# A change to a kernel

A Trainium2 kernel in raw Bass. Each change is traced through the code before it is run; then its result is given, and at the end why.

## The inputs

From the reference program:

~~~python
kernel_name = 'mk_prb_d1_jaxref_r8_17d8d5'
_drawn_inputs = setup_inputs
def setup_inputs(seed: int=0):
    np.random.seed(seed)
    _w = jnp.asarray
    def _L0_attn_setup():
        import jax, jax.numpy as jnp
        import numpy as np
        D_MODEL = 128
        NUM_HEADS = 16
        D_HEAD = 64
        N_CTX = 256
        BATCH = 4
        NEG_INF = -10000000000.0
        key = jax.random.key(seed)
        k1, k2, k3, k4, k5 = jax.random.split(key, 5)
        s = 1.0 / np.sqrt(D_MODEL).astype(np.float32)
        x = jax.random.normal(k1, (BATCH, N_CTX, D_MODEL), dtype=jnp.float32)
        W_K = jax.random.normal(k2, (NUM_HEADS, D_HEAD, D_MODEL), dtype=jnp.float32) * s
        W_Q = jax.random.normal(k3, (NUM_HEADS, D_HEAD, D_MODEL), dtype=jnp.float32) * s
        W_V = jax.random.normal(k4, (NUM_HEADS, D_HEAD, D_MODEL), dtype=jnp.float32) * s
        W_O = jax.random.normal(k5, (D_MODEL, NUM_HEADS * D_HEAD), dtype=jnp.float32) * s
        return {'x': x, 'W_K': W_K, 'W_Q': W_Q, 'W_V': W_V, 'W_O': W_O}
    _L0_attn_in = _L0_attn_setup()
    def _L0_ffn_setup():
        import jax, jax.numpy as jnp
        import numpy as np
        NUM_EXPERTS_TOTAL = 9
        TOP_K = 2
        key = jax.random.key(seed)
        k0, k1, k2, k3, k4 = jax.random.split(key, 5)
        B, S, H, I = (2, 256, 128, 352)
        E = NUM_EXPERTS_TOTAL
        x = jax.random.normal(k0, (B, S, H), dtype=jnp.float32)
        Wr = jax.random.normal(k1, (H, E), dtype=jnp.float32) * 0.02
        Wg = jax.random.normal(k2, (E, H, I), dtype=jnp.float32) * 0.02
        Wu = jax.random.normal(k3, (E, H, I), dtype=jnp.float32) * 0.02
        Wd = jax.random.normal(k4, (E, I, H), dtype=jnp.float32) * 0.02
        return {'x': x, 'Wr': Wr, 'Wg': Wg, 'Wu': Wu, 'Wd': Wd}
    _L0_ffn_in = _L0_ffn_setup()
    _d = {'L0_attn_x': _L0_attn_in['x'], 'L0_attn_W_K': _L0_attn_in['W_K'], 'L0_attn_W_Q': _L0_attn_in['W_Q'], 'L0_attn_W_V': _L0_attn_in['W_V'], 'L0_attn_W_O': _L0_attn_in['W_O'], 'L0_ffn_Wr': _L0_ffn_in['Wr'], 'L0_ffn_Wg': _L0_ffn_in['Wg'], 'L0_ffn_Wu': _L0_ffn_in['Wu'], 'L0_ffn_Wd': _L0_ffn_in['Wd']}
    _x0 = _d['L0_attn_x']
    _d['L0_attn_x'] = jax.random.normal(jax.random.fold_in(jax.random.key(seed), 1), (2, 1024, 128), dtype=_x0.dtype)
    del _x0
    return _d
def setup_inputs(seed=0):
    import zlib
    import numpy as np
    out = dict(_drawn_inputs(seed))
    spreads = {}
    factors = {'L0_ffn_Wr': 8.0, 'L0_ffn_Wg': 8.0, 'L0_ffn_Wu': 8.0, 'L0_ffn_Wd': 8.0}
    for name, (base, spread) in spreads.items():
        noise = np.random.default_rng([zlib.crc32(name.encode()), seed]).standard_normal(out[name].shape)
        drawn = base * np.exp(spread * noise) if base else spread * noise
        out[name] = jnp.asarray(drawn.astype(out[name].dtype))
    for name, factor in factors.items():
        out[name] = (out[name] * factor).astype(out[name].dtype)
    return out
~~~

## The kernel

This version passes the check below. Parts that the changes do not touch are left out, as marked.

~~~python
from contextlib import ExitStack
import concourse.bass as bass
from concourse import mybir
ALU = mybir.AluOpType
ACT = mybir.ActivationFunctionType
AX_X = mybir.AxisListType.X
F32 = mybir.dt.float32
F32R = mybir.dt.float32r
BF16 = mybir.dt.bfloat16
F16 = mybir.dt.float16
I32 = mybir.dt.int32
P = 128
# ... lines 13 to 26 left out
):
    BATCH, S, D = x.shape
    HEADS, DH, _ = W_K.shape
    E, _, I = Wg.shape
    T = BATCH * S
    TT = T // P
    QT = S // P
    BLK = 512
# ... lines 35 to 38 left out
    MT = -(-I // P)
    IP = MT * P
    ILAST = I - (MT - 1) * P
    assert D == P and 2 * DH == P and BATCH == 2 and S == 1024 and MT == 3 and E % 3 == 0
    x_tiles = x.rearrange("b (t p) d -> p (b t) d", p=P)
    out_tiles = out.rearrange("b (t p) d -> p (b t) d", p=P)
    w_pairs = [w.rearrange("(a two) h d -> a (two h) d", two=2) for w in (W_Q, W_K, W_V)]
    SUBS = (2 * T + E * (P - 1)) // P
    xn_dram = nc.dram_tensor("xn_dram", [T, D], F32).ap()
    y_dram = nc.dram_tensor("y_dram", [SUBS * P, D], F32).ap()
    def wait(eng, sem, value):
        if value > 0:
            eng.wait_ge(sem, value)
    with ExitStack() as ctx:
        def sb(name, shape, dt=F32, stack=None):
            return (stack or ctx).enter_context(nc.sbuf_tensor(name, shape, dt))
        def psum(name, shape):
            return ctx.enter_context(nc.psum_tensor(name, shape, F32))
        def sem(name):
            return ctx.enter_context(nc.semaphore(name))
        ps_big = psum("ps_big", [P, 2, 2 * BLK])
        ps_mid = psum("ps_mid", [P, 2, BLK])
        ps_z = psum("ps_z", [P, BLK])
        ps_misc = psum("ps_misc", [P, BLK])
        xT_hi = sb("xT_hi", [P, T], F32R)
        xT_lo = sb("xT_lo", [P, T], F32R)
        res = sb("res", [P, TT, D])
        early = ExitStack()
        xT = sb("xT", [P, T], stack=early)
        early.close()
        early = ExitStack()
        row_hot = sb("row_hot", [P, P, 2 * TT], F16, early)
        early.close()
# ... lines 72 to 75 left out
        eps_col = sb("eps_col", [P, 1])
        unused = sb("unused", [P, 3])
        raw_qkv = sb("raw_qkv", [P, 3, D])
        raw_o = sb("raw_o", [P, P])
        early = ExitStack()
# ... lines 81 to 86 stand in the diff
        def q_stack(b):
            return [sb(f"q_st{b}{h}", [P, S], F32R) for h in range(2)]
        def k_stack(b):
            return [sb(f"k_st{b}{h}", [P, 2, S], F32R) for h in range(2)]
        def v_stack(b):
            return sb(f"v_st{b}", [P, QT, 2, 2, DH], F32R)
        w_hi = sb("w_hi", [P, 3, P], F32R)
        w_lo = sb("w_lo", [P, 3, P], F32R)
        q_parts = sb("q_parts", [P, 2, S], F32R)
        k_parts = sb("k_parts", [P, 2, S], F32R)
        early = ExitStack()
        xn = sb("xn", [P, TT, D], stack=early)
# ... lines 99 to 104 stand in the diff
        v_st = [v_stack(0)]
        early = ExitStack()
        raw_gu = [sb(f"raw_gu{j}", [P, 2, I], stack=early) for j in range(5)]
        raw_d = [sb(f"raw_d{j}", [P, MT, D], stack=early) for j in range(5)]
        early.close()
# ... lines 110 to 113 left out
        moe = ExitStack()
        stats = sb("stats", [P, TT, 6], stack=moe)
        meanvar = sb("meanvar", [P, TT, 2], stack=moe)
        std = sb("std", [P, TT], stack=moe)
        rstd = sb("rstd", [P, TT], stack=moe)
        wr_sb = sb("wr_sb", [P, E], stack=moe)
        rank = sb("rank", [P, TT, E], stack=moe)
        logit = sb("logit", [P, TT, E], stack=moe)
        prob = sb("prob", [P, TT, E], stack=moe)
        left = sb("left", [P, TT, E], stack=moe)
        pick = sb("pick", [P, 2, TT, E], stack=moe)
        vote = sb("vote", [P, TT, E], stack=moe)
        vote_bf = sb("vote_bf", [P, TT, E], BF16, moe)
        top = sb("top", [P, 4, TT], stack=moe)
        cw = sb("cw", [P, TT, E], stack=moe)
        before_bf = sb("before_bf", [P, P], BF16, moe)
        ones_bf = sb("ones_bf", [P, P], BF16, moe)
        sub_nof = sb("sub_nof", [P, SUBS], stack=moe)
        step_no = sb("step_no", [P, TT], stack=moe)
        tok_no = sb("tok_no", [P, 2 * TT], F16, moe)
        not_after = sb("not_after", [P, E, E], stack=moe)
        many = sb("many", [P, E, TT], stack=moe)
        subs = sb("subs", [P, E], stack=moe)
        sums = sb("sums", [P, E, E], stack=moe)
        sub_end = sb("sub_end", [P, E], stack=moe)
        first = sb("first", [P, E], stack=moe)
        place = sb("place", [P, TT, E], stack=moe)
        picked = sb("picked", [P, 2, TT, E], stack=moe)
        posf = sb("posf", [P, 2, TT], stack=moe)
# ... lines 143 to 146 left out
        ended = sb("ended", [P, SUBS, E], stack=moe)
        expf = sb("expf", [P, SUBS], stack=moe)
        exp_i = sb("exp_i", [P, SUBS], I32, moe)
        tok_i = sb("tok_i", [P, SUBS], I32, moe)
        gu_w = sb("gu_w", [P, E, 4 * I], F32R, moe)
        d_w = sb("d_w", [P, E, MT * 2 * D], F32R, moe)
        xg = [sb(f"xg{j}", [P, D], stack=moe) for j in range(4)]
        xg_hi = [sb(f"xg_hi{j}", [P, P], F32R, moe) for j in range(2)]
        xg_lo = [sb(f"xg_lo{j}", [P, P], F32R, moe) for j in range(2)]
        hid = [sb(f"hid{j}", [P, IP], stack=moe) for j in range(2)]
        early = ExitStack()
        row_no = sb("row_no", [P, P, 2 * TT], F16, early)
        early.close()
# ... lines 160 to 165 stand in the diff
        q_st.append(q_stack(1))
        k_st.append(k_stack(1))
        v_st.append(v_stack(1))
        probs = [sb(f"probs{j}", [P, S]) for j in range(4)]
        AREA = 2 * (QT + 2)
        pT_hi = sb("pT_hi", [P, 1 + 2 * AREA, P], F32R)
        pT_lo = sb("pT_lo", [P, 1 + 2 * AREA, P], F32R)
        z_sum = [sb(f"z_sum{j}", [P, BLK]) for j in range(QB)]
        z_hi = [sb(f"z_hi{j}", [P, BLK], F32R) for j in range(QB)]
# ... lines 175 to 181 stand in the diff
        exp_ready = sem("exp_ready"); tok_summed = sem("tok_summed"); tok_ready = sem("tok_ready"); pos_ready = sem("pos_ready")
        xg_in = [sem(f"xg_in{j}") for j in range(4)]
        xgT_ready = sem("xgT_ready"); xghi_done = sem("xghi_done"); xglo_done = sem("xglo_done")
        hT_ready = sem("hT_ready"); hThi_done = sem("hThi_done"); hTlo_done = sem("hTlo_done")
        y_done = sem("y_done"); y_out = [sem(f"y_out{j}") for j in range(4)]
        yg_in = [sem(f"yg_in{j}") for j in range(4)]; res_done = sem("res_done"); pool_step = sem("pool_step")
        const_made = sem("const_made"); pool_order = sem("pool_order"); dve_order = sem("dve_order")
        var_done = sem("var_done"); std_done = sem("std_done"); xn_done = sem("xn_done")
        xT_ready = sem("xT_ready"); xT_copied = sem("xT_copied"); xhi_done = sem("xhi_done"); xlo_done = sem("xlo_done")
        logit_ready = sem("logit_ready"); shifted = sem("shifted"); exped = sem("exped")
        cw_done = sem("cw_done"); weighed = sem("weighed")
        whi_done = sem("whi_done"); wlo_pool = sem("wlo_pool"); wlo_dve = sem("wlo_dve")
        gate_ready = sem("gate_ready"); up_ready = sem("up_ready"); silu_done = sem("silu_done")
        hid_done = sem("hid_done"); down_done = sem("down_done")
        pads_zero = sem("pads_zero"); down_zero = sem("down_zero")
        proj_filled = sem("proj_filled"); proj_copied = sem("proj_copied"); proj_split = sem("proj_split")
        part_rounded = sem("part_rounded"); pool_split = sem("pool_split")
        stacked = {name: sem(f"stacked_{name}") for name in ("q0", "q1", "k0", "k1")}
        s_ready = sem("s_ready"); max_done = sem("max_done"); exp_done = sem("exp_done")
        rden_done = sem("rden_done"); normed = sem("normed")
        t_ready = sem("t_ready"); pT_copied = sem("pT_copied"); pT_split = sem("pT_split")
        pv_done = sem("pv_done"); z_moved = sem("z_moved"); z_summed = sem("z_summed")
        zhi_done = sem("zhi_done"); zlo_done = sem("zlo_done")
        o_ready = sem("o_ready"); o_added = sem("o_added")
        acc_turned = sem("acc_turned"); out_made = sem("out_made")
        z_bank = [ps_z[:, :], ps_big[:, 1, BLK:2 * BLK]]
# ... lines 208 to 214 stand in the diff
            return wlo_dve, DVE_LO.index((e, part)) + 1
        def rows_of(t, e, part):
            return t[:, e, part * 2 * I:(part + 1) * 2 * I]
        def down_of(e, part, rows=slice(0, P), tiles=slice(0, MT - 1)):
            return d_w[rows, e, :].rearrange("p (m two d) -> p m two d", m=MT, two=2)[:, tiles, part, :]
# ... lines 220 to 227 left out
        FIRST_BANK = {"wqkv": ps_z[:, :], "q0": xT_bank[0], "q1": xT_bank[1], "k0": xT_bank[2], "k1": xT_bank[3],
                      "v0": ps_z[:, :], "v1": ps_mid[:, 0, :], "t0": ps_z[:, :], "t1": ps_mid[:, 0, :]}
# ... lines 230 to 256 left out
        def steps(table, p):
            for b in range(2):
                for kind, arg, off in table:
# ... lines 260 to 262 left out
                    at = 2 * (p + up) + half
# ... lines 264 to 326 left out
        def _(sp):
# ... lines 328 to 331 left out
            def load_expert(e):
                j = e % RAWS
                if e >= RAWS:
                    sp.wait_ge(*lo_done(e - RAWS, "g"))
                    sp.wait_ge(*lo_done(e - RAWS, "d"))
                sp.dma_start(raw_gu[j][:, 0, :], Wg[e]).then_inc(raw_in[j], 16)
                sp.dma_start(raw_gu[j][:, 1, :], Wu[e]).then_inc(raw_in[j], 16)
                wd = Wd[e]
                sp.dma_start(raw_d[j][:, 0:MT - 1, :], wd[0:(MT - 1) * P].rearrange("(m r) c -> r m c", r=P)).then_inc(raw_in[j], 16)
                sp.dma_start(raw_d[j][0:ILAST, MT - 1, :], wd[(MT - 1) * P:I]).then_inc(raw_in[j], 16)
# ... lines 342 to 346 left out
            def stack_part(b, name, h, half):
                cols = slice(int(name[1]) * BLK, (int(name[1]) + 1) * BLK)
                rows, dst = slice(DH * h, DH * (h + 1)), slice(DH * half, DH * (half + 1))
                if name[0] == "q":
                    sp.dma_start(q_st[b][h][dst, cols].bitcast(F32), q_parts[rows, half, cols].bitcast(F32)).then_inc(stacked[name], 16)
                else:
                    sp.dma_start(k_st[b][h][dst, :, cols].bitcast(F32), k_parts[rows, :, cols].bitcast(F32)).then_inc(stacked[name], 16)
            def stack(p, b):
                before, made = (p, 0) if b == 1 else (p - 1, 1)
                for name in MISC_ORDER:
                    if name[0] not in "qk":
                        continue
                    wait(sp, *part_done(before, made, name))
                    for h in range(2):
# ... lines 361 to 374 stand in the diff
            sp.wait_ge(wlo_dve, len(DVE_LO))
            first = [(name, h, half) for name in ("q0", "q1", "k0", "k1") for h in range(2) for half in range(2)]
            for n in range(SUBS):
                sp.wait_ge(y_done, n + 1)
                sp.dma_start(y_dram[n * P:(n + 1) * P, :], y_sb[n % 4][:]).then_inc(y_out[n % 4], 16)
                if n < len(first):
                    stack_part(0, *first[n])
            def iteration(p, last):
                if not last:
                    wait(sp, proj_filled, proj_count(p - 1, 1, "wqkv"))
                    load_qkv(p + 1)
                stack(p, 1)
                if not last:
                    wait(sp, proj_filled, proj_count(p, 0, "wo"))
                    load_o(p + 1)
                    stack(p + 1, 0)
# ... lines 391 to 398 left out
        def _(pool):
# ... lines 400 to 412 left out
            pool.affine_select(out=before_bf[:], in_=before_bf[:], compare_op=ALU.is_ge, fill=1.0, base=0,
                               pattern=[[-1, P]], channel_multiplier=1).then_inc(const_made, 1)
            pool.affine_select(out=not_after[:], in_=not_after[:], compare_op=ALU.is_ge, fill=1.0, base=-1,
                               pattern=[[-1, E], [1, E]], channel_multiplier=0).then_inc(const_made, 1)
            pool.memset(ones_bf[:], 1.0).then_inc(const_made, 1)
            for e in range(E):
                last = pool.memset(rank[:, :, e], float(E - e))
            last.then_inc(const_made, 1)
            for j in range(2):
                pool.memset(hid[j][:, I:IP], 0.0)
            pool.iota(row_no[:], [[1, P], [0, 2 * TT]], base=0, channel_multiplier=0, allow_small_or_imprecise_dtypes=True)
            pool.iota(sub_no[:], [[1, SUBS], [0, 2 * TT]], base=0, channel_multiplier=0, allow_small_or_imprecise_dtypes=True)
            pool.iota(sub_nof[:], [[1, SUBS]], base=0, channel_multiplier=0, allow_small_or_imprecise_dtypes=True)
            pool.iota(step_no[:], [[P, TT]], base=0, channel_multiplier=0, allow_small_or_imprecise_dtypes=True)
            pool.iota(tok_no[:], [[0, 2], [P, TT]], base=0, channel_multiplier=1, allow_small_or_imprecise_dtypes=True).then_inc(const_made, 2)
            def split_weights(e, part):
                j = e % RAWS
                if part == "g":
                    pool.wait_ge(whi_done, 3 * e + 1)
                    pool.tensor_tensor(rows_of(gu_w, e, 1), raw_gu[j][:].rearrange("p a c -> p (a c)"),
                                       rows_of(gu_w, e, 0).bitcast(F32), ALU.subtract).then_inc(wlo_pool, 1)
                else:
                    pool.wait_ge(whi_done, 3 * e + 3)
                    pool.tensor_tensor(down_of(e, 1), raw_d[j][:, 0:MT - 1, :], down_of(e, 0).bitcast(F32), ALU.subtract)
                    last = slice(MT - 1, MT)
                    pool.tensor_tensor(down_of(e, 1, slice(0, ILAST), last), raw_d[j][0:ILAST, last, :],
                                       down_of(e, 0, slice(0, ILAST), last).bitcast(F32), ALU.subtract).then_inc(wlo_pool, 1)
            pool.wait_ge(xn_done, TT)
            split_weights(0, "g")
            pool.wait_ge(voted, 1)
            split_weights(0, "d")
            split_weights(1, "g")
            split_weights(1, "d")
            pool.wait_ge(exp_ready, 1)
            split_weights(2, "g")
            split_weights(2, "d")
            pool.wait_ge(tok_ready, 1)
            pool.wait_ge(xn_out, 16 * TB)
            for n in range(SUBS):
                wait(pool, xgT_ready, n - 3)
                pool.indirect_dma_start(xg[n % 4][:], None, xn_dram, bass.IndirectOffsetOnAxis(tok_i[:, n:n + 1], 0)).then_inc(xg_in[n % 4], 16)
            pool.memset(acc[:], 0.0).then_inc(acc_zero, 1)
            pool.wait_ge(down_done, SUBS)
            pool.memset(pT_hi[:, 0, :].bitcast(F32), 0.0)
            pool.memset(pT_lo[:, 0, :].bitcast(F32), 0.0).then_inc(pads_zero, 1)
            def fetch_y(p, k):
                t = 2 * p + k % 2
                pool.indirect_dma_start(yg[k][:], None, y_dram, bass.IndirectOffsetOnAxis(pos_i[:, k // 2, t:t + 1], 0)).then_inc(yg_in[k], 16)
            def add_y(p, k):
                c, t = k // 2, 2 * p + k % 2
                pool.wait_ge(yg_in[k], 16 * (p + 1))
                pool.tensor_tensor(yg[k][:], yg[k][:], w_tok[:, c, t:t + 1].to_broadcast([P, D]), ALU.mult).then_inc(pool_step, 1)
                pool.wait_ge(pool_step, 4 * p + k + 1)
                pool.tensor_tensor(res[:, t, :], res[:, t, :], yg[k][:], ALU.add).then_inc(res_done, 1)
# ... lines 467 to 497 left out
            for p in range(-1, PAIRS + 1):
                if p == 0:
                    for j in range(4):
                        pool.wait_ge(y_out[j], 16 * (SUBS // 4))
# ... lines 502 to 505 left out
        def _(act):
            def split_expert(e, gate_up=True, down=True):
                j = e % RAWS
                act.wait_ge(raw_in[j], 64 * (e // RAWS + 1))
# ... lines 510 to 514 left out
            def round_gate_up(e, j):
                nc.scalar.activation(rows_of(gu_w, e, 0), raw_gu[j][:].rearrange("p a c -> p (a c)"), ACT.Copy).then_inc(whi_done, 1)
            def round_down(e, j):
                nc.scalar.activation(down_of(e, 0), raw_d[j][:, 0:MT - 1, :], ACT.Copy).then_inc(whi_done, 1)
                last = slice(MT - 1, MT)
                nc.scalar.activation(down_of(e, 0, slice(0, ILAST), last), raw_d[j][0:ILAST, last, :], ACT.Copy).then_inc(whi_done, 1)
            def copy_proj(p, b, name, bank=ps_misc[:, :]):
# ... lines 522 to 530 left out
                elif name[0] in POOLED and p >= 0:
                    c = int(name[1])
                    wait(act, pool_split, pooled_count(p, b, name) - 2)
# ... lines 534 to 578 left out
            def round_x(n):
                act.wait_ge(xgT_ready, n + 1)
                wait(act, up_ready, n - 1)
                nc.scalar.activation(xg_hi[n % 2][:], ps_misc[:, 0:P], ACT.Copy).then_inc(xghi_done, 1)
            def gate(n):
                act.wait_ge(gate_ready, n + 1)
                wait(act, hid_done, n - 1)
                nc.scalar.activation(silu[n % 2][:], ps_big[:, n % 2, 0:I], ACT.Silu).then_inc(silu_done, 1)
            def round_h(n):
                act.wait_ge(hT_ready, n + 1)
                wait(act, down_done, n - 1)
                nc.scalar.activation(hT_hi[n % 2][:], ps_mid[:, n % 2, 0:IP], ACT.Copy).then_inc(hThi_done, 1)
# ... lines 591 to 599 left out
            def exp(p, n):
# ... lines 601 to 604 left out
                else:
                    wait(act, t_ready, group_count(p - 1, n - 4 + 2 * UPH))
                nc.scalar.activation(probs[n % 4][:, 0:width], ps_big[:, n % 2, off:off + width], ACT.Exp,
                                     bias=neg_max[:, n:n + 1], accum_out=den[:, n:n + 1]).then_inc(exp_done, 1)
            def copy_probs(p, n, g):
                i, job = UNITS[n % UPH][1], job_of(n)
                if n % 4 == 0 and g == 0:
                    wait(act, pv_done, pv_count(p, n // UPH, job - 3))
# ... lines 613 to 620 left out
            def move_z(p, b, z):
# ... lines 622 to 624 left out
                wait(act, zlo_done, zl_count(p, b, j) - 2)
                nc.scalar.activation(z_sum[j][DH * h:DH * (h + 1), :], z_bank[z % 2][other, :], ACT.Copy).then_inc(z_moved, 1)
            def copy_z(p, b, j):
                act.wait_ge(z_summed, z_count(p, b, 3 - j))
                wait(act, o_ready, o_count(p, b, j) - 2)
                nc.scalar.activation(z_hi[j][:], z_sum[j][:], ACT.Copy).then_inc(zhi_done, 1)
            preload(ACT.Exp, 2)
            act.wait_ge(down_done, SUBS)
# ... lines 633 to 650 left out
        def _(dve):
# ... lines 652 to 684 left out
            nc.vector.memset(d_w[:, :, (MT - 1) * 2 * D:MT * 2 * D].bitcast(F32), 0.0).then_inc(down_zero, 1)
# ... lines 686 to 704 left out
            def split_weights(e, part):
                j = e % RAWS
                if part == "g":
                    dve.wait_ge(whi_done, 3 * e + 1)
                    nc.vector.tensor_tensor(rows_of(gu_w, e, 1), raw_gu[j][:].rearrange("p a c -> p (a c)"),
                                            rows_of(gu_w, e, 0).bitcast(F32), ALU.subtract).then_inc(wlo_dve, 1)
                else:
                    dve.wait_ge(whi_done, 3 * e + 3)
                    nc.vector.tensor_tensor(down_of(e, 1), raw_d[j][:, 0:MT - 1, :], down_of(e, 0).bitcast(F32), ALU.subtract)
                    last = slice(MT - 1, MT)
                    nc.vector.tensor_tensor(down_of(e, 1, slice(0, ILAST), last), raw_d[j][0:ILAST, last, :],
                                            down_of(e, 0, slice(0, ILAST), last).bitcast(F32), ALU.subtract).then_inc(wlo_dve, 1)
# ... lines 717 to 737 left out
            nc.vector.tensor_tensor(vote_bf[:], pick[:, 0], pick[:, 1], ALU.add).then_inc(voted, 1)
# ... lines 739 to 759 left out
            nc.vector.tensor_tensor(sub_hot[:], sub_hot[:], tok_no[:].unsqueeze(1).to_broadcast([P, SUBS, 2 * TT]), ALU.mult).then_inc(sub_scaled, 1)
            nc.vector.tensor_tensor(row_hot[:], row_h[:].unsqueeze(1).to_broadcast([P, P, 2 * TT]), row_no[:], ALU.is_equal).then_inc(row_ready, 1)
            then(nc.vector.tensor_tensor(ended[:], sub_end[:].unsqueeze(1).to_broadcast([P, SUBS, E]),
                                         sub_nof[:].unsqueeze(2).to_broadcast([P, SUBS, E]), ALU.is_le))
            then(nc.vector.tensor_reduce(expf[:], ended[:], AX_X, ALU.add))
# ... lines 765 to 768 left out
            nc.vector.tensor_copy(tok_i[:], ps_mid[:, 1, 0:SUBS]).then_inc(tok_ready, 1)
            for e, part in DVE_LO[:8]:
                split_weights(e, part)
            def weigh(step):
                if step == 0:
                    nc.vector.tensor_tensor(vote[:], pick[:, 0], pick[:, 1], ALU.add).then_inc(weighed, 1)
                if step == 1:
                    dve.wait_ge(exped, 1)
                    dve.wait_ge(weighed, 1)
                    nc.vector.tensor_tensor(left[:], vote[:], prob[:], ALU.mult).then_inc(weighed, 1)
                if step == 2:
                    dve.wait_ge(weighed, 2)
                    nc.vector.tensor_reduce(top[:, 3, :], left[:], AX_X, ALU.add).then_inc(weighed, 1)
                if step == 3:
                    dve.wait_ge(weighed, 3)
                    nc.vector.reciprocal(top[:, 2, :], top[:, 3, :]).then_inc(weighed, 1)
                if step == 4:
                    dve.wait_ge(weighed, 4)
                    nc.vector.tensor_tensor(cw[:], left[:], spread(top[:, 2, :]), ALU.mult).then_inc(weighed, 1)
                if step == 5:
                    dve.wait_ge(weighed, 5)
                    nc.vector.tensor_tensor(picked[:], cw[:].unsqueeze(1).to_broadcast([P, 2, TT, E]), pick[:], ALU.mult).then_inc(weighed, 1)
                if step == 6:
                    dve.wait_ge(weighed, 6)
                    nc.vector.tensor_reduce(w_tok[:], picked[:], AX_X, ALU.add).then_inc(cw_done, 1)
            def split_x(n):
                dve.wait_ge(xghi_done, n + 1)
                nc.vector.tensor_tensor(xg_lo[n % 2][:], ps_misc[:, 0:P], xg_hi[n % 2][:].bitcast(F32), ALU.subtract).then_inc(xglo_done, 1)
            def hidden(n):
                dve.wait_ge(silu_done, n + 1)
                dve.wait_ge(up_ready, n + 1)
                wait(dve, hT_ready, n - 1)
                nc.vector.tensor_tensor(hid[n % 2][:, 0:I], ps_big[:, n % 2, BLK:BLK + I], silu[n % 2][:], ALU.mult).then_inc(hid_done, 1)
# ... lines 802 to 831 stand in the diff
            def split_probs(p, n, g):
                i, job = UNITS[n % UPH][1], job_of(n)
                count = group_count(p, n) - i // TPB + g
                tiles = min(TPB, i + 1 - g * TPB)
                bank = group_bank(n, g)
                dve.wait_ge(pT_copied, count)
                t = pT_tile(job, g * TPB, i % 2)
                at = slice(t, t + 2 * tiles - 1, 2)
                nc.vector.tensor_tensor(pT_lo[:, at, :], ps_mid[:, bank, 0:tiles * P].rearrange("p (t q) -> p t q", t=tiles),
                                        pT_hi[:, at, :].bitcast(F32), ALU.subtract).then_inc(pT_split, 1)
            def sum_z(p, b, z):
# ... lines 843 to 845 left out
                nc.vector.tensor_tensor(z_sum[j][rows, :], z_bank[z % 2][rows, :], z_sum[j][rows, :], ALU.add).then_inc(z_summed, 1)
            def add_o(p, b, j):
                dve.wait_ge(o_ready, o_count(p, b, j))
                blk = slice(b * S + j * BLK, b * S + (j + 1) * BLK)
                nc.vector.tensor_tensor(acc[:, blk], ps_misc[:, :], acc[:, blk], ALU.add).then_inc(o_added, 1)
            def add_x(b, j):
# ... lines 852 to 855 left out
                nc.vector.tensor_tensor(res[:, tiles, :], ps_misc[:, :].rearrange("p (t d) -> p t d", t=TPB),
                                        res[:, tiles, :], ALU.add).then_inc(out_made, 1)
            def iteration(p):
                for kind, arg, at, b, live in steps(DVE_ORDER, p):
                    if kind == "C" and not live and (at, b) == (PAIRS - 1, 1):
                        for j in TURN_AT.get(arg, []):
# ... lines 862 to 868 stand in the diff
                    if kind == "L":
                        k, g = arg.split(".")
                        split_probs(at, b * UPH + int(k), int(g))
                    if kind == "Z":
                        sum_z(at, b, int(arg))
                    if kind == "C" and arg[0] == "o":
                        add_o(at, b, int(arg[1]))
                    if kind == "C" and arg[0] != "o":
                        split_proj(at, b, arg)
# ... lines 878 to 884 left out
        def _(pe):
            def product(dst, w, m, start=True, stop=True):
                nc.tensor.matmul(dst, w[0], m[0], start=start, stop=False, skip_group_check=True)
                nc.tensor.matmul(dst, w[1], m[0], start=False, stop=False, skip_group_check=True)
                return nc.tensor.matmul(dst, w[0], m[1], start=False, stop=stop, skip_group_check=True)
            def fill_proj(name, half_next, bank=ps_misc[:, :]):
# ... lines 891 to 895 left out
                elif name[0] in "qkv":
                    m, c = "qkv".index(name[0]), int(name[1])
                    blk = slice(half_next * S + c * BLK, half_next * S + (c + 1) * BLK)
# ... lines 899 to 904 left out
            def keep_warm(dst, count):
                for _ in range(count):
                    nc.tensor.matmul(dst, w_hi[:, 0, :], xT_hi[:, 0:BLK], start=True, stop=True, skip_group_check=True)
# ... lines 908 to 929 left out
            for name in PROJ_FIRST[1:]:
                if name == "t0":
                    pe.wait_ge(proj_copied, 7)
                if name == "k1":
                    pe.wait_ge(voted, 1)
                    counts = ps_mid[:, 1, 0:(TT + 1) * E]
                    nc.tensor.matmul(counts[:, 0:TT * E], before_bf[:], vote_bf[:].rearrange("p t e -> p (t e)"), start=True, stop=False, skip_group_check=True)
                    for t in range(TT):
                        ins = nc.tensor.matmul(counts[:, (t + 1) * E:].rearrange("p (t e) -> p t e", e=E), ones_bf[:],
                                               vote_bf[:, t:t + 1, :].to_broadcast([P, TT - t, E]), start=False, stop=t == TT - 1, skip_group_check=True)
                    ins.then_inc(counted, 1)
                fill_proj(name, 0, FIRST_BANK[name])
            keep_warm(ps_misc[:, :], 14)
            pe.wait_ge(sub_scaled, 1)
            pe.wait_ge(row_ready, 1)
            for t in range(2 * TT):
                ins = nc.tensor.matmul(ps_mid[:, 1, 0:SUBS], row_hot[:, :, t], sub_hot[:, :, t], start=t == 0, stop=t == 2 * TT - 1, skip_group_check=True)
# ... lines 947 to 950 left out
            keep_warm(ps_z[:, :], 12)
            def turn_x(n):
                pe.wait_ge(xg_in[n % 4], 16 * (n // 4 + 1))
                wait(pe, xglo_done, n)
                nc.tensor.transpose(ps_misc[:, 0:P], xg[n % 4][:], ident[:]).then_inc(xgT_ready, 1)
            def gate_up(n):
                v = pe.value_load(exp_i[0:1, n:n + 1], min_val=0, max_val=E - 1)
                def w(k):
                    return gu_w[:, bass.ds(v, 1), k * I:(k + 1) * I].rearrange("p a c -> p (a c)")
                pe.wait_ge(xglo_done, n + 1)
                wait(pe, hid_done, n - 1)
                for k, done in ((0, gate_ready), (1, up_ready)):
                    dst = ps_big[:, n % 2, k * BLK:k * BLK + I]
                    nc.tensor.matmul(dst, xg_hi[n % 2][:], w(2 + k), start=True, stop=False, skip_group_check=True)
                    nc.tensor.matmul(dst, xg_hi[n % 2][:], w(k), start=False, stop=False, skip_group_check=True)
                    nc.tensor.matmul(dst, xg_lo[n % 2][:], w(k), start=False, stop=True, skip_group_check=True).then_inc(done, 1)
                return v
            def turn_h(n):
                pe.wait_ge(hid_done, n + 1)
                wait(pe, hTlo_done, n - 1)
                for mt in range(MT):
                    cols = slice(mt * P, (mt + 1) * P)
                    ins = nc.tensor.transpose(ps_mid[:, n % 2, cols], hid[n % 2][:, cols], ident[:])
                ins.then_inc(hT_ready, 1)
            def down(n, v):
# ... lines 976 to 1004 stand in the diff
                for c in range(i // TPB + 1):
                    if n % UPH == 0:
                        pe.wait_ge(stacked[f"k{c}"], 64 * (2 * p + half + 1))
                        pe.wait_ge(stacked[f"q{c}"], 64 * (2 * p + half + 1))
                wait(pe, exp_done, unit_count(p, n) - 2)
                off, width, parts = score_cols(i)
                diag = off + width - P
                w = q_st[half][h][:, i * P:(i + 1) * P]
                for c0, c1 in parts:
                    masked = c0 <= diag < c1
                    if masked:
                        nc.tensor.matmul(ps_big[:, n % 2, diag:diag + P], ident_bf[:], causal_bf[:],
                                         start=True, stop=False, skip_group_check=True)
                    for part in range(2):
# ... lines 1019 to 1024 stand in the diff
                    pe.wait_ge(normed, unit_count(p, n))
                count = group_count(p, n) - i // TPB + g
                bank = group_bank(n, g)
                wait(pe, pT_split, count - 2)
# ... lines 1029 to 1032 left out
            def probs_v(p, b, job, k0, k1):
                h, m = JOBS[job]
                if k0 == 0:
                    pe.wait_ge(pT_split, group_count(p, b * UPH + last_unit(job)))
                    if job % 4 < 2:
                        wait(pe, z_summed, z_count(p, b, 2 * (job // 4) + job % 2) - 2)
# ... lines 1039 to 1043 left out
                for kt in range(k0, k1):
                    t = pT_tile(job, kt, 0)
                    at = slice(t, t + 2) if kt < tiles - 1 else slice(0, t + 2, t + 1)
                    w = v_st[b][:, kt, h, :, :].rearrange("p a c -> p (a c)")
                    nc.tensor.matmul(dst, w, pT_hi[:, at, :], start=kt == 0, stop=False, skip_group_check=True)
                    ins = nc.tensor.matmul(dst, w, pT_lo[:, at, :], start=False, stop=kt == tiles - 1, skip_group_check=True)
# ... lines 1050 to 1052 left out
            def misc_free():
                if last_misc:
                    s, value = last_misc.pop()
                    wait(pe, s, value)
# ... lines 1057 to 1068 left out
            def output(p, b, j):
# ... lines 1070 to 1073 left out
                product(ps_misc[:, :], (wo_hi[:], wo_lo[:]), (z_hi[j][:], z_lo[j][:])).then_inc(o_ready, 1)
                last_misc.append((o_added, o_count(p, b, j)))
            def turn_sum(b, j):
                misc_free()
                pe.wait_ge(o_added, o_count(PAIRS - 1, b, j))
                for t in range(TPB):
                    cols = slice(b * S + j * BLK + t * P, b * S + j * BLK + (t + 1) * P)
# ... lines 1081 to 1087 stand in the diff
                    if kind == "M" and not live and (at, b) == (PAIRS - 1, 1):
                        for j in TURN_AT.get(arg, []):
# ... lines 1090 to 1096 stand in the diff
                        turn_probs(at, b * UPH + int(k), int(g))
                    if kind == "V":
                        job, piece = arg.split(".")
                        probs_v(at, b, int(job), *PIECES[2 * JOBS[int(job)][1] + 2][int(piece)])
                    if kind == "M" and arg[0] == "o":
                        output(at, b, int(arg[1]))
# ... lines 1103 to 1108 stand in the diff
            for j in OUTS:
                turn_sum(1, j)
_INS = ["L0_attn_x", "L0_attn_W_K", "L0_attn_W_Q", "L0_attn_W_V", "L0_attn_W_O",
        "L0_ffn_Wr", "L0_ffn_Wg", "L0_ffn_Wu", "L0_ffn_Wd"]
_OUTS = [((2, 1024, 128), "float32")]
def kernel(**inputs):
# ... lines 1115 to 1120 left out
    for name in _INS:
        a = _np.ascontiguousarray(inputs[name])
        arrays[f"in_{name}_dram"] = a
        args.append(nc.dram_tensor(f"in_{name}_dram", a.shape, _mybir.dt.from_np(a.dtype), kind="ExternalInput").ap())
    for i, (shape, dtype) in enumerate(_OUTS):
        dt = _mybir.dt.from_np(_np.dtype(dtype))
        args.append(nc.dram_tensor(f"out_{i}_dram", shape, dt, kind="ExternalOutput").ap())
# ... lines 1128 to 1131 left out
~~~

## The check

Each version is built for the chip and then run in the instruction-level simulator with its race detector on. The run must end, and the outputs must be finite and agree with the reference within bounds. A version can fail by a data race, a semaphore race, a deadlock, NaN or inf, wrong values, a read of memory that it has not written, or a refusal by the build. The simulator fills memory that was never written with NaN and refuses most reads of bytes that still belong to an earlier tile. The race detector takes semaphore waits and drains, with what follows from them, as order. Queue order serves between TensorE's matmuls and transposes, except in the row-tile case below; on another engine it does not order a compute instruction's write after an earlier compute instruction's read, whatever the distance. It also counts as data races, when nothing orders them, two engines on one PSUM bank and 32-partition quadrant, reads included; two matmuls from different row tiles of one tiling mode into one bank and quadrant; and two Pool instructions in which different Q7 cores both read or both write the same 16 partitions, the cores being counted from each operand's start partition. A wait on an engine's compute instruction covers its earlier compute instructions. Most reads of SBUF or PSUM bytes last written under another tensor's name are refused, padding included.

## Change 1, to the kernel above

~~~diff
--- before.py
+++ after.py
@@ -81,6 +81,9 @@
         sub_no = sb("sub_no", [P, SUBS, 2 * TT], F16, early)
         early.close()
         y_sb = [sb(f"y_sb{j}", [P, D]) for j in range(4)]
+        early = ExitStack()
+        raw_d6 = sb("raw_d6", [P, MT, D], stack=early)
+        early.close()
         yg = [sb(f"yg{j}", [P, D]) for j in range(4)]
         pos_i = sb("pos_i", [P, 2, TT], I32)
         w_tok = sb("w_tok", [P, 2, TT])
@@ -99,6 +102,9 @@
         early.close()
         early = ExitStack()
         sub_hot = sb("sub_hot", [P, SUBS, 2 * TT], F16, early)
+        early.close()
+        early = ExitStack()
+        raw_gu6 = sb("raw_gu6", [P, 2, I], stack=early)
         early.close()
         part_raw = [sb(f"part_raw{j}", [P, BLK]) for j in range(2)]
         vT = sb("vT", [P, S])
@@ -160,6 +166,8 @@
         silu = [sb(f"silu{j}", [P, I], stack=moe) for j in range(2)]
         hT_hi = [sb(f"hT_hi{j}", [P, IP], F32R, moe) for j in range(2)]
         hT_lo = [sb(f"hT_lo{j}", [P, IP], F32R, moe) for j in range(2)]
+        raw_gu += [sb("raw_gu5", [P, 2, I], stack=moe), raw_gu6]
+        raw_d += [sb("raw_d5", [P, MT, D], stack=moe), raw_d6]
         moe.close()
         wo_hi = sb("wo_hi", [P, D], F32R)
         wo_lo = sb("wo_lo", [P, D], F32R)
@@ -175,7 +183,7 @@
         z_lo = [sb(f"z_lo{j}", [P, BLK], F32R) for j in range(QB)]
         x_in = [sem(f"x_in{g}") for g in range(TB)]; xn_out = sem("xn_out")
         wr_in = sem("wr_in"); qkv_in = sem("qkv_in"); o_in = sem("o_in")
-        raw_in = [sem(f"raw_in{j}") for j in range(5)]
+        raw_in = [sem(f"raw_in{j}") for j in range(7)]
         out_sent = sem("out_sent")
         acc_zero = sem("acc_zero"); voted = sem("voted"); counted = sem("counted")
         sub_ready = sem("sub_ready"); sub_scaled = sem("sub_scaled"); row_ready = sem("row_ready")
@@ -208,7 +216,9 @@
         xT_bank = [ps_big[:, g // 2, (g % 2) * BLK:(g % 2 + 1) * BLK] for g in range(TB)]
         POOL_LO = [(e, part) for e in range(3) for part in "gd"]
         DVE_LO = [(3, "g"), (3, "d"), (4, "g"), (4, "d"), (5, "g"), (6, "g"), (7, "g"), (8, "g"), (5, "d"), (6, "d"), (7, "d"), (8, "d")]
-        RAWS = 5
+        RAWS = 7
+        def y_bank(n):
+            return ps_misc if n == SUBS - 1 else ps_z
         def lo_done(e, part):
             if (e, part) in POOL_LO:
                 return wlo_pool, POOL_LO.index((e, part)) + 1
@@ -361,14 +371,14 @@
                         for half in range(2):
                             stack_part(b, name, h, half)
             load_qkv(0)
-            for e in range(RAWS):
+            for e in range(5):
                 load_expert(e)
             load_o(0)
             for g in range(TB):
                 sp.wait_ge(xn_done, (g + 1) * TPB)
                 tiles = slice(g * TPB, (g + 1) * TPB)
                 sp.dma_start(xn_dram.rearrange("(t p) d -> p t d", p=P)[:, tiles, :], xn[:, tiles, :]).then_inc(xn_out, 16)
-            for e in range(RAWS, E):
+            for e in range(5, E):
                 load_expert(e)
             sp.wait_ge(tok_summed, 1)
             sp.wait_ge(wlo_pool, len(POOL_LO))
@@ -802,30 +812,35 @@
             def split_h(n):
                 dve.wait_ge(hThi_done, n + 1)
                 nc.vector.tensor_tensor(hT_lo[n % 2][:], ps_mid[:, n % 2, 0:IP], hT_hi[n % 2][:].bitcast(F32), ALU.subtract).then_inc(hTlo_done, 1)
-            def sum_y(n):
-                dve.wait_ge(down_done, n + 1)
-                wait(dve, y_out[n % 4], 16 * (n // 4))
-                nc.vector.tensor_reduce(y_sb[n % 4][:], ps_z[:, 0:2 * D].rearrange("p (two d) -> p d two", two=2), AX_X, ALU.add).then_inc(y_done, 1)
-            split_x(0)
-            split_x(1)
-            for e, part in DVE_LO[8:]:
-                split_weights(e, part)
-            for n in range(SUBS + 2):
-                if n < SUBS:
-                    hidden(n)
-                if n + 2 < SUBS:
-                    split_x(n + 2)
-                if 1 <= n <= SUBS:
-                    split_h(n - 1)
-                if n >= 2:
-                    sum_y(n - 2)
-                weigh(n - 6)
-            dve.wait_ge(acc_zero, 1)
             def row_max(p, n):
                 off, width, _ = score_cols(UNITS[n % UPH][1])
                 dve.wait_ge(s_ready, unit_count(p, n))
                 nc.vector.tensor_reduce(neg_max[:, n:n + 1], ps_big[:, n % 2, off:off + width], AX_X, ALU.max,
                                         negate=True).then_inc(max_done, 1)
+            def sum_y(n):
+                dve.wait_ge(down_done, n + 1)
+                wait(dve, y_out[n % 4], 16 * (n // 4))
+                nc.vector.tensor_reduce(y_sb[n % 4][:], y_bank(n)[:, 0:2 * D].rearrange("p (two d) -> p d two", two=2), AX_X, ALU.add).then_inc(y_done, 1)
+            split_x(0)
+            split_x(1)
+            for e, part in DVE_LO[8:10]:
+                split_weights(e, part)
+            for n in range(SUBS + 2):
+                if n < SUBS:
+                    hidden(n)
+                if n == 0:
+                    for e, part in DVE_LO[10:]:
+                        split_weights(e, part)
+                if n + 2 < SUBS:
+                    split_x(n + 2)
+                if 1 <= n <= SUBS:
+                    split_h(n - 1)
+                if n == SUBS:
+                    row_max(0, 0)
+                if n >= 2:
+                    sum_y(n - 2)
+                weigh(n - 6)
+            dve.wait_ge(acc_zero, 1)
             def recip(p, n):
                 dve.wait_ge(exp_done, unit_count(p, n))
                 nc.vector.reciprocal(rden[:, n:n + 1], den[:, n:n + 1]).then_inc(rden_done, 1)
@@ -862,7 +877,7 @@
                             add_x(0, j)
                     if not live:
                         continue
-                    if kind == "X":
+                    if kind == "X" and (at, b, arg) != (0, 0, "0"):
                         row_max(at, b * UPH + int(arg))
                     if kind == "R":
                         recip(at, b * UPH + int(arg))
@@ -976,29 +991,14 @@
                 pe.wait_ge(hTlo_done, n + 1)
                 if n == 0:
                     pe.wait_ge(*lo_done(E - 1, "d"))
-                wait(pe, y_done, n)
+                if n < SUBS - 1:
+                    wait(pe, y_done, n)
                 for mt in range(MT):
                     cols = slice(mt * P, (mt + 1) * P)
                     w = d_w[:, bass.ds(v, 1), mt * 2 * D:(mt + 1) * 2 * D].rearrange("p a c -> p (a c)")
-                    nc.tensor.matmul(ps_z[:, 0:2 * D], hT_hi[n % 2][:, cols], w, start=mt == 0, stop=False, skip_group_check=True)
-                    ins = nc.tensor.matmul(ps_z[:, 0:2 * D], hT_lo[n % 2][:, cols], w, start=False, stop=mt == MT - 1, skip_group_check=True)
+                    nc.tensor.matmul(y_bank(n)[:, 0:2 * D], hT_hi[n % 2][:, cols], w, start=mt == 0, stop=False, skip_group_check=True)
+                    ins = nc.tensor.matmul(y_bank(n)[:, 0:2 * D], hT_lo[n % 2][:, cols], w, start=False, stop=mt == MT - 1, skip_group_check=True)
                 ins.then_inc(down_done, 1)
-            turn_x(0)
-            turn_x(1)
-            keep_warm(ps_z[:, :], 10)
-            pe.wait_ge(wlo_pool, len(POOL_LO))
-            pe.wait_ge(*lo_done(E - 1, "g"))
-            loaded = {}
-            for n in range(SUBS + 2):
-                if n < SUBS:
-                    loaded[n] = gate_up(n)
-                if n + 2 < SUBS:
-                    turn_x(n + 2)
-                if 1 <= n <= SUBS:
-                    turn_h(n - 1)
-                if n >= 2:
-                    down(n - 2, loaded.pop(n - 2))
-            pe.wait_ge(y_done, SUBS)
             def scores(p, n):
                 half, (h, i) = n // UPH, UNITS[n % UPH]
                 seen = {u[1] // TPB for u in UNITS[:n % UPH]}
@@ -1019,6 +1019,23 @@
                         ins = nc.tensor.matmul(ps_big[:, n % 2, c0:c1], w, k_st[half][h][:, part, c0 - off:c1 - off],
                                                start=part == 0 and not masked, stop=part == 1, skip_group_check=True)
                 ins.then_inc(s_ready, 1)
+            turn_x(0)
+            turn_x(1)
+            keep_warm(ps_z[:, :], 10)
+            pe.wait_ge(wlo_pool, len(POOL_LO))
+            pe.wait_ge(*lo_done(E - 1, "g"))
+            loaded = {}
+            for n in range(SUBS + 2):
+                if n < SUBS:
+                    loaded[n] = gate_up(n)
+                if n + 2 < SUBS:
+                    turn_x(n + 2)
+                if 1 <= n <= SUBS:
+                    turn_h(n - 1)
+                if n == SUBS:
+                    scores(0, 0)
+                if n >= 2:
+                    down(n - 2, loaded.pop(n - 2))
             def turn_probs(p, n, g):
                 i = UNITS[n % UPH][1]
                 if g == 0:
@@ -1081,7 +1098,6 @@
                     ins = nc.tensor.transpose(ps_misc[:, t * P:(t + 1) * P], acc[:, cols], ident[:])
                 ins.then_inc(acc_turned, 1)
                 last_misc.append((out_made, turn_count(b, j)))
-            pe.wait_ge(pads_zero, 1)
             def iteration(p):
                 last_misc[:] = [bank_read(at, b, arg) for kind, arg, at, b, live in steps(PE_ORDER, p - 1) if kind == "M" and live][-1:]
                 for kind, arg, at, b, live in steps(PE_ORDER, p):
@@ -1090,7 +1106,7 @@
                             turn_sum(0, j)
                     if not live:
                         continue
-                    if kind == "S":
+                    if kind == "S" and (at, b, arg) != (0, 0, "0"):
                         scores(at, b * UPH + int(arg))
                     if kind == "T":
                         k, g = arg.split(".")
@@ -1103,6 +1119,9 @@
                     if kind == "M" and arg[0] != "o":
                         project(at, b, arg)
             for p in range(-1, PAIRS + 1):
+                if p == 0:
+                    pe.wait_ge(pads_zero, 1)
+                    pe.wait_ge(y_done, SUBS)
                 iteration(p)
             for j in TURN_LATE:
                 turn_sum(0, j)
~~~

### Trace

**Step 1. Hunks in order.**
- Allocation: `raw_d6` is opened and closed just before `yg`, and `raw_gu6` just before `part_raw`. `raw_gu5` and `raw_d5` go at the end of `moe`, and both lists grow to seven.
- `raw_in` grows to seven semaphores, `RAWS` goes 5 to 7, and `y_bank(n)` gives `ps_misc` for the last sub-tile and `ps_z` otherwise.
- SP: the first loop is `range(5)`, the second `range(5, E)`.
- DVE: `row_max(0, 0)` moves into the expert loop at n == SUBS. `DVE_LO[10:]` moves behind `hidden(0)`, and `sum_y` reads `y_bank(n)`. The later "X" for unit 0 is skipped.
- PE: `down` drops the `y_done` wait for the last n and writes `y_bank(n)`. `scores(0, 0)` is issued at n == SUBS, and its later "S" is skipped. The `pads_zero` and `y_done` SUBS waits move to p == 0.

**Step 2. Sizes.** T = 2048, TT = 16, E = 9, I = 352, MT = 3. SUBS = (4096 + 9·127) // 128 = 5239 // 128 = 40. Per partition:
- `sub_no` 40·32·2 = 2560 bytes
- `y_sb` 4·512 = 2048
- `raw_d6` 3·128·4 = 1536
- `yg` 2048
- `xn` 16·128·4 = 8192
- `sub_hot` 2560
- `raw_gu6` 2·352·4 = 2816
- `part_raw` 4096

**Step 3. What lies under `raw_d6`?** `sub_no` opens at some address X and is closed at once, then `y_sb` takes X to X+2048. `raw_d6` takes X+2048 to X+3584. `sub_no` covers X to X+2560. The overlap is 512 bytes, which is `raw_d6[:, 0, :]` against the rows of `sub_no` for sub-tiles 32 to 39. Pool writes `sub_no` by `pool.iota(sub_no[:], ...)`. The lines that read it are left out, but `sub_hot` is its natural user.

**Step 4. What lies under `raw_gu6`?** `xn`, `sub_hot` and `raw_gu6` each open from the same stack top and close before the next. `part_raw` then takes the same start. So `raw_gu6` covers the first 2816 bytes of `xn` (tiles 0 to 4 and half of tile 5) and all 2560 bytes of `sub_hot`. Its first half, the 1408 bytes of `Wg[6]`, covers tiles 0, 1 and most of tile 2 of `xn`.

**Step 5. What holds the load of expert 6 back?** In `load_expert(e)` the only waits are under `if e >= RAWS:`. With `RAWS` = 7:
- e = 0 to 4: no wait, slots 0 to 4, as before.
- e = 5: j = 5, no wait. The slot is new, in `moe`, placed after `hT_lo`.
- e = 6: j = 6, no wait.
- e = 7: j = 0, waits `lo_done(0, "g")` and `lo_done(0, "d")`; `raw_in[0]` is awaited at 128.
- e = 8: j = 1, waits on expert 1.

Before the change e = 6 had j = 1 and waited for both lo parts of expert 1. That wait has gone with the constant. The remaining waits on the SP queue before e = 6 are those of the xn loop, `sp.wait_ge(xn_done, (g + 1) * TPB)`, the last at 16. They say that `xn` has been written. They say nothing of its readers.

**Step 6. `xn` read against the `Wg[6]` write.** At g = 0, SP issues `sp.dma_start(xn_dram...[:, tiles, :], xn[:, tiles, :]).then_inc(xn_out, 16)`, which reads `xn` bytes 0 to 2047. At g = 1 it reads 2048 to 4095. No SP line waits on `xn_out`; the printed wait is Pool's, `pool.wait_ge(xn_out, 16 * TB)`. SP then issues expert 5's four DMAs and `sp.dma_start(raw_gu[6][:, 0, :], Wg[6])`, which writes bytes 0 to 1407 of the same space. Could the shared queue order them? The Trainium skill's DMA page says that completion is not FIFO per issuing engine and that only the completion semaphore orders two DMAs. It does grant that descriptors of one ring finish reading in order on one engine, but nothing orders across the sixteen engines, and the detector takes semaphore waits and drains. The read and the write are therefore unordered.

**Step 7. `sub_hot` against `raw_gu6`.** DVE writes `sub_hot` at `tensor_tensor(sub_hot[:], sub_hot[:], tok_no...)`, and PE reads it in the loop over `row_hot[:, :, t], sub_hot[:, :, t]`. Those follow `voted` and `counted`, hence follow all of `xn`. SP waits for neither `sub_scaled` nor `tok_ready` before expert 6; `sp.wait_ge(tok_summed, 1)` stands after the whole load loop. The DMA may land before, during or after the building of `sub_hot`. If before, DVE overwrites expert 6's gate and up weights. If during, token numbers are damaged. Waits in left-out DVE lines behind the last `xn_done` cannot keep SP from writing bytes of `xn` still being read, nor order the write behind PE's read of `sub_hot` unless SP itself waits.

**Step 8. `sub_no` against `raw_d6`.** The first of the two `Wd[6]` DMAs writes `raw_d6[:, 0:2, :]`, whose first 512 bytes are the tail of `sub_no`. SP has no wait for `const_made` or `sub_ready` either. This is a second conflict of the same cause.

**Step 9. Slots' later life.** `yg` is first fetched after Pool's `y_out` waits. `y_out` follows SP's `wait_ge(wlo_dve, len(DVE_LO))`, so the splits of expert 6 are over by then; this end of `raw_d6` closes. `raw_gu6` is freed to `part_raw`, whose first use is partly in left-out lines.

**Step 10. Last sub-tile in `ps_misc`.** `down(39)` writes `ps_misc[:, 0:256]`. The last transposes there were `turn_x(39)`, and its readers end by `xglo_done` 40, awaited in `gate_up(39)`. The write closes. PE itself awaits `y_done` of its reader `sum_y(39)` only at p == 0, while `iteration(-1)` runs earlier. Whether that iteration fills `ps_misc` for a live step depends on left-out tables, so this stays open.

**Step 11. `scores(0, 0)` early.** It writes `ps_big[:, 0, ...]` after `turn_h(39)`, which waited for `hid_done` 40; that covers `hidden(38)` and, through `silu_done`, `gate(38)`. `row_max(0, 0)` waits `s_ready`. `stacked["q0"]` and `stacked["k0"]` come from SP's n < 16 trips, fed by `y_done` 1 to 16, long before n == 40. No cycle appears.

**Step 12. `DVE_LO[10:]` behind `hidden(0)`.** PE's `gate_up` needs `lo_done(8, "g")`, index 8, issued before the loop. `down(0)` needs `lo_done(8, "d")`, index 12, which DVE issues after `hidden(0)`. `hidden(0)` needs only `gate_up(0)`. The order closes.

**Step 13. Weighing.** The missing wait before expert 6 leaves a DMA write over `xn`, `sub_hot` and `sub_no` with nothing between them, on every schedule. The earliest pair is the `xn_out` read of tiles 0 to 3 and the `Wg[6]` load. A refused read under another name, or wrong values, could come of the same overlap, but the unordered pair is met first. The forecast is a data race.

Verdict before the run: it fails with a data race (chance of passing: 4 in 100).

### Result

The version failed with a data race.

~~~text
RaceCondition: Single-core race (core 0)
WRITE(raw_gu6) without proper synchronization with prior op READ(xn) which is PE instruction #65, but this WRITE is only synchronized with PE instructions through #0. The current op is SDMA packets on HWDGE queue of SP (qSPDynamicHW) engines 0,1,2,3,4,5,6,7,8,9,10,11,12,13,14,15 (#37 on engine 0).
Prior Instruction I-7255 :  PE Matmult wait:S[xn_done]>=1 out=[dt.float32@ps_big_set:[[2048, 128], [1, 128]]] in=[dt.float32@ident_set:[[128, 128], [1, 128]], dt.float32@xn_set:[[2048, 128], [1, 128]]] start_tensor_calc=True stop_tensor_calc=True is_transpose=True tile_size=(128, 128) tile_position=(0, 0) 
Current Instruction I-93 :  SP DMACopy out=[dt.float32@raw_gu6_set:[[704, 128], [1, 352]]] in=[dt.float32@in_L0_ffn_Wg_dram_set+270336:[[352, 128], [1, 352]]] queue=qSPDynamicHW mode=Copy oob_is_err=True cce_op=AluOpType.bypass single_packet=False ant_dge_precooked=True  update:S[raw_in6]+=16
~~~

## Trying a fix

Steps 5 to 8: I-93, the `Wg[6]` load into `raw_gu6`, knows PE only through #0; reader #65 transposes `xn`. SP needs `tok_ready` and all of `xn_out`. Expert 8 should take the overlaid slot: its load already followed `tok_ready` before the change, so no new cycle arises.

~~~diff
--- before.py
+++ after.py
@@ -218,4 +218,5 @@
         DVE_LO = [(3, "g"), (3, "d"), (4, "g"), (4, "d"), (5, "g"), (6, "g"), (7, "g"), (8, "g"), (5, "d"), (6, "d"), (7, "d"), (8, "d")]
         RAWS = 7
+        RAW_SLOT = [0, 1, 2, 3, 4, 5, 0, 1, 6]
         def y_bank(n):
             return ps_misc if n == SUBS - 1 else ps_z
@@ -341,8 +342,11 @@
             sp.dma_start(wr_sb[:], Wr).then_inc(wr_in, 16)
             def load_expert(e):
-                j = e % RAWS
-                if e >= RAWS:
-                    sp.wait_ge(*lo_done(e - RAWS, "g"))
-                    sp.wait_ge(*lo_done(e - RAWS, "d"))
+                j = RAW_SLOT[e]
+                if e == E - 1:
+                    sp.wait_ge(tok_ready, 1)
+                    sp.wait_ge(xn_out, 16 * TB)
+                elif j < e:
+                    sp.wait_ge(*lo_done(j, "g"))
+                    sp.wait_ge(*lo_done(j, "d"))
                 sp.dma_start(raw_gu[j][:, 0, :], Wg[e]).then_inc(raw_in[j], 16)
                 sp.dma_start(raw_gu[j][:, 1, :], Wu[e]).then_inc(raw_in[j], 16)
@@ -516,6 +520,6 @@
         def _(act):
             def split_expert(e, gate_up=True, down=True):
-                j = e % RAWS
-                act.wait_ge(raw_in[j], 64 * (e // RAWS + 1))
+                j = RAW_SLOT[e]
+                act.wait_ge(raw_in[j], 64 * RAW_SLOT[:e + 1].count(j))
                 if gate_up:
                     round_gate_up(e, j)
@@ -714,5 +718,5 @@
                 nc.vector.tensor_tensor(xT_lo[:, blk], xT_bank[g], xT_hi[:, blk].bitcast(F32), ALU.subtract).then_inc(xlo_done, 1)
             def split_weights(e, part):
-                j = e % RAWS
+                j = RAW_SLOT[e]
                 if part == "g":
                     dve.wait_ge(whi_done, 3 * e + 1)
~~~

`tok_ready` follows the token matmuls, hence the PE transposes of `xn` and the uses of `sub_hot` and likely `sub_no`; `xn_out` at `16 * TB` covers the stores. Experts 6 and 7 reuse slots 0 and 1 at count 128, expert 8 takes slot 6 at 64. A left-out use of `e % RAWS` would break the mapping. The open point of step 10, `ps_misc` during `iteration(-1)`, remains the larger risk; a pass is still more likely. Chance of passing: 77 in 100.

The patched version passed the check.

The pass confirms the order added before expert 8's load. The patch cures the fault and keeps seven slots, but experts 6 and 7 again wait for slots, those of experts 0 and 1. That `sub_no`'s readers are covered, and that no left-out line uses `e % RAWS`, was a guess. Pool's `j = e % RAWS` agrees only for experts 0 to 5. It serves because Pool splits only experts 0 to 2, but it should follow `RAW_SLOT`. The run does not show whether the `xn_out` wait is needed besides `tok_ready`. The patched version was not run on a chip.

## Why change 1 failed

A load into bytes that other tensors use earlier needs, on the engine that issues it, waits or explicit drains that cover each of their readers and writers. An earlier DMA read in the same ring comes before the write without either. For a DMA that reads what an earlier DMA wrote, the Trainium skill's DMA page says: the issuing engine must wait, and a shared queue is no substitute. Before the change `raw_gu` held five slots, allocated after `v_st`, while `part_raw` and `vT` took the 8192 bytes of `xn`; no expert load wrote there.

A chip is exposed too: no wait on the DMA's queue covers PE's read or the later building of `sub_hot`, so weights or tokens can be damaged. How often was not measured.

The trace in hindsight. The forecast was right. Steps 4 and 5 decided it: the overlap, and the missing wait on any reader of `xn`. Step 13 is false in "The earliest pair is the `xn_out` read of tiles 0 to 3": the message's pair has PE's transpose read of `xn`, which no step named. Step 6's "therefore unordered" is not shown either: within one ring a later write comes after an earlier read, so that pair races only where its packets take different engines. Steps 7 and 8 named two further overlaps, `sub_hot` and `sub_no`; the patched version keeps both and puts expert 8's load behind `tok_ready`. Step 10's open doubt about `ps_misc` during `iteration(-1)` is settled for the simulator, since those lines stand unchanged in the patched version. Step 9 rested on left-out lines for where `fetch_y` is called, and step 12 on ACT's left-out order. Step 12 is false in "`hidden(0)` needs only `gate_up(0)`": `hidden(0)` also waits for `silu_done`, which ACT's `gate(0)` raises.

To carry over. When more buffers let a load skip its reuse wait, list every engine and every DMA that reads or writes the earlier tensors at the new buffer's bytes, and find what orders the load after each: a wait or an explicit drain on the issuing engine that covers it or, for a DMA read, the same ring; a wait that the old tensor was written does not cover its readers.
